# A change to a kernel

A Trainium2 kernel in raw Bass. Each change is traced through the code before it is run; then its result is given, and at the end why.

## The inputs

From the reference program:

~~~python
kernel_name = 'mk_hybrid_d2_jaxref_r8_68a1e7'
~~~

The reference program's inputs, by name, type and shape:

~~~text
L0_attn_a_x: float32 [2, 512, 256]
L0_attn_a_Wq: float32 [256, 2048]
L0_attn_a_Wk: float32 [256, 2048]
L0_attn_a_Wv: float32 [256, 2048]
L0_attn_a_Wo: float32 [2048, 256]
L0_attn_a_betas: float32 [1, 16, 1, 128]
L0_attn_b_Wq: float32 [256, 2048]
L0_attn_b_bq: float32 [2048]
L0_attn_b_Wk: float32 [256, 2048]
L0_attn_b_bk: float32 [2048]
L0_attn_b_Wv: float32 [256, 2048]
L0_attn_b_bv: float32 [2048]
L0_attn_b_Wo: float32 [2048, 256]
L0_attn_b_bo: float32 [256]
L0_ffn_gate_w: float32 [8, 256]
L0_ffn_shared_gate_w: float32 [1, 256]
L0_ffn_shared_gate_up_w: float32 [1408, 256]
L0_ffn_shared_down_w: float32 [256, 704]
L0_ffn_w13: float32 [8, 352, 256]
L0_ffn_w2: float32 [8, 256, 176]
L1_attn_a_Wq: float32 [256, 256]
L1_attn_a_bq: float32 [256]
L1_attn_a_Wk: float32 [64, 256]
L1_attn_a_bk: float32 [64]
L1_attn_a_Wv: float32 [64, 256]
L1_attn_a_bv: float32 [64]
L1_attn_a_Wo: float32 [256, 256]
L1_attn_a_bo: float32 [256]
L1_attn_b_Wq: float32 [256, 256]
L1_attn_b_Wk: float32 [256, 64]
L1_attn_b_Wv: float32 [256, 64]
L1_attn_b_Wout: float32 [256, 256]
L1_ffn_gate_w: float32 [8, 256]
L1_ffn_w1: float32 [8, 256, 352]
L1_ffn_w2: float32 [8, 176, 256]
L1_ffn_sw1: float32 [176, 256]
L1_ffn_sw2: float32 [176, 256]
L1_ffn_sw3: float32 [256, 176]
~~~

## The kernel

This version passes the check below. Parts that the changes do not touch are left out, as marked.

~~~python
from contextlib import ExitStack
import concourse.bass as bass
from concourse import mybir
ALU = mybir.AluOpType
ACT = mybir.ActivationFunctionType
AX = mybir.AxisListType
F32 = mybir.dt.float32
F32R = mybir.dt.float32r
BF16 = mybir.dt.bfloat16
U32 = mybir.dt.uint32
I32 = mybir.dt.int32
P = 128
B, S, D = 2, 512, 256
TOK = B * S
NT = TOK // P
TB = S // P
DC = D // P
HALF = 512
NHALF = TOK // HALF
LN_EPS = 1e-5
NEG = -1e30
N_EXP, TOP_K, INTER = 8, 2, 176
# ... lines 23 to 25 left out
TILES = (TOK * TOP_K + N_EXP * (P - 1)) // P
SH_GATE, SH_UP, SH_DOWN = 0, DC * P, 2 * DC * P
# ... lines 28 to 35 stand in the diff
    return ap.unsqueeze(len(ap.shape)).broadcast_to([*ap.shape, n])
def signals(n):
# ... lines 38 to 40 left out
        self.engine, self.sem, self.n = engine, sem, 0
# ... lines 42 to 61 left out
class Norm:
    def __init__(self, nc, ctx, sem, name, res, banks, xn=None):
        sb = lambda what, shape: ctx.enter_context(nc.sbuf_tensor(f"{name}_{what}", shape, F32))
        self.res, self.banks = res, banks
        self.stats, self.moments = sb("stats", [P, NT, 6]), sb("moments", [P, NT, 2])
        self.var, self.power, self.rstd = sb("var", [P, NT]), sb("power", [P, NT]), sb("rstd", [P, NT])
        self.xn = sb("xn", [P, NT, D]) if xn is None else xn
        self.stats_done, self.moments_done = sem("ln_stats_done"), sem("ln_moments_done")
        self.pool_step, self.rstd_done = sem("ln_pool_step"), sem("ln_rstd_done")
        self.normed, self.turned = sem("ln_normed"), sem("ln_turned")
# ... lines 72 to 110 left out
    def tensor(self, pe):
        for k in range(NHALF * DC):
            h, c = divmod(k, DC)
            pe.wait_ge(self.normed, (h + 1) * TB)
# ... lines 115 to 118 left out
    def scalar(self, act):
        for k in range(NHALF * DC):
            h, c = divmod(k, DC)
            act.wait_ge(self.turned, k + 1)
            act.activation(self.res.xh[:, c, h * HALF:(h + 1) * HALF], self.banks[k],
# ... lines 124 to 144 stand in the diff
        logits_t = sb("logits_t", [P, TOK])
        logits, shifted = sb("logits", [P, NT, GATES]), sb("shifted", [P, NT, N_EXP])
        probs, row_max, row_sum = sb("probs", [P, NT, N_EXP]), sb("row_max", [P, NT]), sb("row_sum", [P, NT])
        gate_exp = sb("gate_exp", [P, NT])
        top8, at8 = sb("top8", [P, NT, 8]), sb("at8", [P, NT, 8], U32)
        at_f = sb("at_f", [P, NT, TOP_K])
        hit = sb("hit", [P, TOP_K, NT, N_EXP])
        hits = sb("hits", [P, NT, N_EXP], BF16)
        token_w = sb("token_w", [P, NT, TOP_K])
        full = sb("full", [P, N_EXP], I32)
        tiles = sb("tiles", [P, N_EXP])
# ... lines 156 to 192 stand in the diff
        block = ctx.enter_context(nc.Block())
# ... lines 194 to 237 stand in the diff
                at = slice(half * HALF, (half + 1) * HALF)
                for c in range(DC):
                    w = slice(column + c * P, column + (c + 1) * P)
# ... lines 241 to 264 stand in the diff
                          start=True, stop=False, skip_group_check=True)
                for t in range(NT):
                    later = NT - t
                    last = pe.matmul(rank_bank[:, (t + 1) * N_EXP:(NT + 1) * N_EXP], ones[:],
# ... lines 269 to 274 stand in the diff
                pe.wait_ge(norm.lo_done, norm.ready(half))
                at = slice(half * HALF, (half + 1) * HALF)
# ... lines 277 to 280 left out
            pe.wait_ge(logits_copied, NHALF)
            for t in range(NT):
# ... lines 283 to 306 stand in the diff
                last.then_inc(xt_ready, 1)
            def expert_up(i):
                pe.wait_ge(xe_done, i + 1)
# ... lines 310 to 316 stand in the diff
                    last = pe.matmul(u_bank[i % 2][:, 0:2 * INTER], xe[:, i % 2, x], expert_of(P, i, w),
                                     start=c == 0, stop=c == DC - 1, skip_group_check=True)
                last.then_inc(u_ready, 1)
            def turn_h(i):
                pe.wait_ge(h_e_done, i + 1)
                if i >= 2:
                    pe.wait_ge(he_done, i - 1)
                else:
                    pe.wait_ge(acc_read, i + 1)
# ... lines 326 to 329 left out
            def expert_down(i):
                pe.wait_ge(he_done, i + 1)
# ... lines 332 to 356 left out
            for i in range(TILES):
# ... lines 358 to 361 left out
                    expert_up(i + 2)
# ... lines 363 to 379 stand in the diff
                               ACT.Copy).then_inc(logits_copied, 1)
            act.wait_ge(shifted_done, 1)
# ... lines 382 to 404 stand in the diff
                act.activation(xe[:, i % 2, :], xt_bank[i % 2][:, 0:D], ACT.Copy).then_inc(xe_done, 1)
            def silu_of(i):
                act.wait_ge(u_ready, i + 1)
# ... lines 408 to 414 stand in the diff
                act.activation(he[0:IHALF, i % 2, :], ht_bank[i % 2][0:IHALF, 0:D], ACT.Copy).then_inc(he_done, 1)
            def y_out(i):
                act.wait_ge(y_ready, i + 1)
# ... lines 418 to 453 stand in the diff
            dve.tensor_tensor(shifted[:], logits[:, :, 0:N_EXP], spread(row_max[:], N_EXP),
                              ALU.subtract).then_inc(shifted_done, 1)
            dve.wait_ge(exp_done, 2 if owner_is_gated else 1)
# ... lines 457 to 465 left out
            then(dve.tensor_copy(at_f[:], at8[:, :, 0:TOP_K]))
            for k in range(TOP_K):
# ... lines 468 to 473 stand in the diff
                then(dve.reciprocal(row_sum[:], row_sum[:]))
                then(dve.tensor_tensor(token_w[:], top8[:, :, 0:TOP_K], spread(row_sum[:], TOP_K), ALU.mult))
            else:
                then(dve.tensor_copy(token_w[:], top8[:, :, 0:TOP_K]))
# ... lines 478 to 544 stand in the diff
GROUPS = HEADS // GROUP
# ... lines 546 to 549 left out
def wide_stage(nc, name, res, t):
    scale = 1.0 / DH ** 0.5
    with ExitStack() as ctx:
        sem = ctx.enter_context(Semaphores(nc, name))
        sb = lambda what, shape, dt=F32: ctx.enter_context(nc.sbuf_tensor(f"{name}_{what}", shape, dt))
        banks = [ctx.enter_context(nc.psum_tensor(f"{name}_bank{i}", [P, HALF], F32)) for i in range(8)]
        acc, s_bank, t_bank, o_bank, fill_bank = banks[:2], banks[2:4], banks[4:6], banks[6], banks[7]
        ring = (*s_bank, *t_bank)
        norm = Norm(nc, ctx, sem, f"{name}_ln", res, [b[:] for b in ring])
        scratch = sb("scratch", [P, 2 * TB, HALF])
# ... lines 560 to 583 left out
        bo_added, acc_read = sem("bo_added"), sem("acc_read")
# ... lines 585 to 600 left out
        def fills_of_step(i, b, h, more):
# ... lines 602 to 605 left out
            mine = [(i + b, 1 - b, kind, f) for kind, f in fills[n * h:n * (h + 1)]]
# ... lines 607 to 660 left out
            def fill(i, b, kind, f, bank):
                both = lambda c, at: (res.xh[:, c, at], res.xl[:, c, at])
                if kind == "k":
                    if f == 0:
                        pe.wait_ge(w_split[0], i + 1)
                    for c in range(DC):
                        last = product(pe, bank[:], weights(0, c, f * DH, DH), both(c, slice(b * S, (b + 1) * S)),
                                       c == 0, c == DC - 1)
                    last.then_inc(k_ready, 1)
                if kind == "q":
                    for j in range(2):
                        sub = slice((2 * f + j) * DH, (2 * f + j + 1) * DH)
                        for c in range(DC):
                            both_batches = tuple(x[:, c, :].rearrange("p (b n) -> p b n", b=B)[:, :, bass.ds(i * P, P)]
                                                 for x in (res.xh, res.xl))
                            last = product(pe, bank[:, j * B * P:(j + 1) * B * P], (wq_hi[:, c, sub], wq_lo[:, c, sub]),
                                           both_batches, j == 0 and c == 0, c == DC - 1)
                    last.then_inc(q_ready, 1)
                if kind == "v":
                    if f == 0:
                        pe.wait_ge(w_split[1], i + 1)
                    for c in range(DC):
                        last = product(pe, bank[:], both(c, slice(b * S + f * P, b * S + (f + 1) * P)),
                                       weights(1, c, 0, WIDE), c == 0, c == DC - 1)
                    last.then_inc(v_ready, 1)
# ... lines 686 to 908 left out
SLOT = P // KV_HEADS
# ... lines 910 to 914 left out
        sem = ctx.enter_context(Semaphores(nc, name))
        sb = lambda what, shape, dt=F32: ctx.enter_context(nc.sbuf_tensor(f"{name}_{what}", shape, dt))
        banks = [ctx.enter_context(nc.psum_tensor(f"{name}_bank{i}", [P, HALF], F32)) for i in range(8)]
        acc, s_bank, t_bank, o_bank = banks[:2], banks[2:5], banks[5:7], banks[7]
        norm = Norm(nc, ctx, sem, f"{name}_ln", res, [b[:] for b in banks[2:6]])
# ... lines 920 to 942 left out
        o_ready, o_hi_done, o_lo_done, out_done, acc_read = (
            sem("o_ready"), sem("o_hi_done"), sem("o_lo_done"), sem("out_done"), sem("acc_read"))
# ... lines 945 to 1210 left out
        sem = ctx.enter_context(Semaphores(nc, name))
        sb = lambda what, shape, dt=F32: ctx.enter_context(nc.sbuf_tensor(f"{name}_{what}", shape, dt))
        banks = [ctx.enter_context(nc.psum_tensor(f"{name}_bank{i}", [P, HALF], F32)) for i in range(8)]
        acc, s_bank, o_bank, sum_bank = banks[:2], banks[2:6], banks[6], banks[7]
        v_bank = (*acc, o_bank, s_bank[2])
        norm = Norm(nc, ctx, sem, f"{name}_ln", res, [b[:] for b in s_bank])
# ... lines 1217 to 1222 left out
        ones = sb("ones", [P, 2])
        raw = sb("raw", [P, 2, S])
# ... lines 1225 to 1250 left out
        o_hi_done, o_lo_done, out_done, acc_read = sem("o_hi_done"), sem("o_lo_done"), sem("out_done"), sem("acc_read")
# ... lines 1252 to 1335 left out
            def spread(b, a, bank):
                if 2 * b + a:
                    pe.wait_ge(rms_applied, 2 * b + a)
                for j in range(TB):
                    last = pe.matmul(bank[:, j * P:(j + 1) * P], rms[:, a, b * TB + j:b * TB + j + 1].broadcast_to([P, P]),
                                     res.ident[:], start=j == 0, stop=True, skip_group_check=True)
                last.then_inc(rms_spread, 1)
# ... lines 1343 to 1537 left out
SEG = 64
# ... lines 1539 to 1544 left out
def recurrent_stage(nc, name, res, t):
    scale = 1.0 / DH ** 0.5
    with ExitStack() as ctx:
        sem = ctx.enter_context(Semaphores(nc, name))
        sb = lambda what, shape, dt=F32: ctx.enter_context(nc.sbuf_tensor(f"{name}_{what}", shape, dt))
        memory_bank = [ctx.enter_context(nc.psum_tensor(f"{name}_memory{b}", [P, 2, HALF], F32)) for b in range(B)]
        work = [ctx.enter_context(nc.psum_tensor(f"{name}_work{i}", [P, HALF], F32)) for i in range(4)]
# ... lines 1552 to 1554 left out
        norm = Norm(nc, ctx, sem, f"{name}_ln", res, [w[:] for w in work],
                    read_nat[:].rearrange("p a b n -> p (a b n)")[:, 0:NT * D].rearrange("p (t d) -> p t d", d=D))
# ... lines 1557 to 1574 left out
        x_reloaded, x_stored, x_back = sem("x_reloaded"), sem("x_stored"), sem("x_back")
# ... lines 1576 to 1590 left out
        O_SLOT = (0, 1, 2, 0)
        o_part = [(t["wa_o"][i:i + 1], O_SLOT[i], 1 + i // 3) for i in range(o_parts)]
        in_slot = (3, 2, 2)
# ... lines 1594 to 1601 left out
        JOBS = [(kind, m) for m in range(CHAINS) for kind in ("v", "q", "turn")]
# ... lines 1603 to 1703 left out
            def fill(G, m, slot, bank, ready):
                b, h = divmod(m, GROUP)
                for c in range(DC):
                    w = slice(c * WIDE + h * DH, c * WIDE + (h + 1) * DH)
                    last = product(pe, bank[:], (w_hi[:, slot, w], w_lo[:, slot, w]),
                                   (res.xh[:, c, batch(b)], res.xl[:, c, batch(b)]), c == 0, c == DC - 1)
                last.then_inc(ready, 1)
# ... lines 1711 to 1909 left out
        def _(dve):
# ... lines 1911 to 1972 left out
            def mix(G, m):
                dve.wait_ge(read_turned, CHAINS * G + m + 1)
                dve.wait_ge(dot_done, signals(CHAINS * G + m + 1))
                halves = lambda ap: ap.rearrange("p (j s n) -> p j s n", s=2, n=SEG)
# ... lines 1977 to 2035 left out
class Residual:
    def __init__(self, nc, ctx):
        sb = lambda what, shape, dt=F32: ctx.enter_context(nc.sbuf_tensor(what, shape, dt))
# ... lines 2039 to 2042 left out
        self.causal = sb("causal", [P, P], BF16)
# ... lines 2044 to 2051 stand in the diff
        block = ctx.enter_context(nc.Block())
        @block.sync
        def _(sp):
# ... lines 2055 to 2063 stand in the diff
            dve.memset(res.zeros[:], 0.0).then_inc(made, 1)
            dve.wait_ge(loaded, 48)
            dve.tensor_copy(res.ident_bf[:], res.ident[:]).then_inc(made, 1)
        @block.gpsimd
        def _(pool):
            pool.wait_ge(made, 1)
            pool.memset(res.causal[:], 0.0).then_inc(made, 1)
            pool.memset(res.zero[:], 0.0).then_inc(made, 1)
            pool.wait_ge(made, 4)
            pool.affine_select(out=res.causal[:], in_=res.causal[:], compare_op=ALU.is_ge, fill=NEG,
                               base=0, pattern=[[-1, P]], channel_multiplier=1).then_inc(made, 1)
            pool.wait_ge(made, 5)
def store_stage(nc, res, out):
    with ExitStack() as ctx:
        stored = ctx.enter_context(nc.semaphore("stored"))
# ... lines 2079 to 2083 left out
STAGES = ['L0_attn_a', 'L0_ffn', 'L0_attn_b', 'L0_ffn', 'L1_attn_a', 'L1_ffn', 'L1_attn_b', 'L1_ffn']
def build_program(nc, t, out, stages=STAGES):
# ... lines 2086 to 2093 stand in the diff
                recurrent_stage(nc, name, res, t)
            if kind == "L0_ffn":
# ... lines 2096 to 2107 left out
    whole = np.zeros((n, P, SH_COLS), np.float32)
    for k in range(n):
        at = slice(k * P, min((k + 1) * P, len(gate)))
# ... lines 2111 to 2117 left out
    whole = np.zeros((N_EXP, P, EXP_COLS), np.float32)
# ... lines 2119 to 2125 left out
    at = 0
# ... lines 2127 to 2130 left out
def routing_layout(np):
    experts, some = np.arange(N_EXP), np.arange(P)
    earlier = (some[:, None] < some[None, :]).astype(np.float32)
# ... lines 2134 to 2141 stand in the diff
    return whole.reshape(*a.shape[:-2], P)
def gqa_layout(np, wq, wk, wv, wo):
# ... lines 2144 to 2193 left out
    half = HD // 2
# ... lines 2195 to 2213 left out
~~~

## The check

Each version is built for the chip and then run in the instruction-level simulator with its race detector on. The run must end, and the outputs must be finite and agree with the reference within bounds. A version can fail by a data race, a semaphore race, a deadlock, NaN or inf, wrong values, a read of memory that it has not written, or a refusal by the build. The simulator fills memory that was never written with NaN and refuses most reads of bytes that still belong to an earlier tile.

## Change 1, to the kernel above

~~~diff
--- before.py
+++ after.py
@@ -28,8 +28,15 @@
 SH_COLS = SH_DOWN + D
 EXP_DOWN = 2 * DC * INTER
 EXP_COLS = EXP_DOWN + 2 * D
-XG_GROUP, XG_RING, Y_RING = 4, 16, 4
-XG_LOADS = -(-TILES // XG_GROUP)
+ROWS = TOP_K * NT
+XG_RING, Y_RING = 8, 4
+AT_ORDER = P
+AT_OWNER = AT_ORDER + 2 * N_EXP * N_EXP
+AT_SLOT = AT_OWNER + TILES * N_EXP
+AT_TILE = AT_SLOT + P
+AT_BLOCK = AT_TILE + TILES
+AT_PART = AT_BLOCK + ROWS
+TABLE_COLS = AT_PART + 1 + TILES
 def f32(ap):
     return ap.bitcast(F32)
 def spread(ap, n):
@@ -124,21 +131,25 @@
                            ACT.Copy).then_inc(self.hi_done, 1)
 def ffn_stage(nc, name, res, shared, experts, gate_w, routing, scratch, owner_is_gated, renormalise):
     n_shared = shared.shape[0]
-    rows_in, rows_out = scratch
+    n_first = n_shared if n_shared < 4 else n_shared - 2
+    x_rows, y_rows = scratch
     with ExitStack() as ctx:
         sem = ctx.enter_context(Semaphores(nc, name))
         sb = lambda what, shape, dt=F32: ctx.enter_context(nc.sbuf_tensor(f"{name}_{what}", shape, dt))
         banks = [ctx.enter_context(nc.psum_tensor(f"{name}_bank{i}", [P, HALF], F32)) for i in range(8)]
         acc, gate_bank, up_bank = banks[:4], (banks[4], banks[6]), (banks[5], banks[7])
-        logit_bank, token_bank, rank_bank = banks[0:2], banks[2], banks[3]
+        logit_bank, token_bank, rank_bank, list_bank = banks[0:2], banks[2], banks[3], banks[0]
         xt_bank, u_bank, ht_bank, y_bank = (banks[4], banks[7]), banks[5:7], banks[0:2], banks[2:4]
         norm = Norm(nc, ctx, sem, f"{name}_ln", res, [b[:] for b in banks[4:8]])
-        raw = sb("raw", [P, 2, SH_COLS])
+        raw = sb("raw", [P, 3, SH_COLS])
         w_hi, w_lo = sb("w_hi", [P, 3, SH_COLS], F32R), sb("w_lo", [P, 3, SH_COLS], F32R)
         e = sb("expert_w", [P, N_EXP, EXP_COLS])
-        tables = sb("routing", [P, P + 2 * N_EXP * N_EXP + TILES * N_EXP])
-        order = tables[:, P:P + 2 * N_EXP * N_EXP].rearrange("p (a e f) -> p a e f", a=2, e=N_EXP)
-        tile_iota = tables[:, P + 2 * N_EXP * N_EXP:].rearrange("p (i e) -> p i e", e=N_EXP)
+        tables = sb("routing", [P, TABLE_COLS])
+        order = tables[:, AT_ORDER:AT_OWNER].rearrange("p (a e f) -> p a e f", a=2, e=N_EXP)
+        tile_of_expert = tables[:, AT_OWNER:AT_SLOT].rearrange("p (i e) -> p i e", e=N_EXP)
+        slot_iota, tile_iota = tables[:, AT_SLOT:AT_TILE], tables[:, AT_TILE:AT_BLOCK]
+        block_id, partition = tables[:, AT_BLOCK:AT_PART], tables[:, AT_PART:AT_PART + 1]
+        spare_row = tables[:, AT_PART + 1:AT_PART + 1 + TILES]
         earlier, ones = sb("earlier", [P, P], BF16), sb("ones", [P, P], BF16)
         gate_raw = sb("gate_raw", [P, DC, P])
         gate_hi, gate_lo = sb("gate_hi", [P, DC, P], F32R), sb("gate_lo", [P, DC, P], F32R)
@@ -156,37 +167,42 @@
         before = sb("before", [P, 2, N_EXP, N_EXP])
         base, upto = sb("base", [P, N_EXP]), sb("upto", [P, N_EXP])
         slot, mine = sb("slot", [P, NT, N_EXP]), sb("mine", [P, TOP_K, NT, N_EXP])
-        position_f, position = sb("position_f", [P, TOP_K, NT]), sb("position", [P, TOP_K, NT], U32)
+        position = sb("position", [P, ROWS])
+        in_tile_int, in_tile, in_slot = sb("in_tile_int", [P, ROWS], I32), sb("in_tile", [P, ROWS]), sb("in_slot", [P, ROWS])
+        slot_hit = sb("slot_hit", [P, ROWS, P], BF16)
+        tile_hit = sb("tile_hit", [P, ROWS, 3, TILES], BF16)
+        row, spare = sb("row", [P, TILES]), sb("spare", [P, TILES])
+        to_row, from_row = sb("to_row", [P, TILES], I32), sb("from_row", [P, TILES], I32)
         passed, owner_f = sb("passed", [P, TILES, N_EXP]), sb("owner_f", [P, TILES])
         owner = sb("owner", [P, TILES], I32)
         silu, h_full = sb("silu", [P, NHALF, HALF]), sb("h_full", [P, NHALF, HALF])
         h_hi, h_lo = sb("h_hi", [P, 2, TOK], F32R), sb("h_lo", [P, 2, TOK], F32R)
         xg = sb("xg", [P, XG_RING, D])
-        yg = xg[:].rearrange("p (t k) d -> p t k d", k=TOP_K)
+        yg = sb("yg", [P, TOP_K, NT, D])
         xe = sb("xe", [P, 2, D])
         silu_e, h_e = sb("silu_e", [P, 2, INTER]), sb("h_e", [P, 2, INTER])
         he = sb("he", [P, 2, 2 * P])
         y = sb("y", [P, Y_RING, D])
-        raw_loaded = [sem("raw_loaded0"), sem("raw_loaded1")]
+        raw_loaded = [sem(f"raw_loaded{i}") for i in range(3)]
         raw_hi_done, raw_lo_done = sem("raw_hi_done"), sem("raw_lo_done")
         w_used = sem("w_used")
-        tables_loaded, ones_made = sem("tables_loaded"), sem("ones_made")
+        tables_loaded, earlier_made = sem("tables_loaded"), sem("earlier_made")
         gate_loaded, gate_hi_done, gate_split = sem("gate_loaded"), sem("gate_hi_done"), sem("gate_split")
         logits_ready, logits_copied, logits_back = sem("logits_ready"), sem("logits_copied"), sem("logits_back")
         shifted_done, exp_done, step = sem("shifted_done"), sem("exp_done"), sem("vector_step")
-        hits_done, ranked = sem("hits_done"), sem("ranked")
-        position_done, owner_done = sem("position_done"), sem("owner_done")
-        scattered = sem("scattered")
+        hits_done, ranked, slot_hit_done, listed = sem("hits_done"), sem("ranked"), sem("slot_hit_done"), sem("listed")
+        rows_known, owner_done = sem("rows_known"), sem("owner_done")
+        x_stored = sem("x_stored")
         gate_ready, up_ready = sem("gate_ready"), sem("up_ready")
         silu_done, h_done, h_hi_done, h_lo_done = sem("silu_done"), sem("h_done"), sem("h_hi_done"), sem("h_lo_done")
         acc_read = sem("acc_read")
-        xg_loaded = [sem(f"xg_loaded{g}") for g in range(XG_LOADS)]
+        xg_loaded = [sem(f"xg_loaded{r}") for r in range(XG_RING)]
         xt_ready, xe_done, e_loaded = sem("xt_ready"), sem("xe_done"), sem("expert_w_loaded")
         u_ready, silu_e_done, h_e_done = sem("u_ready"), sem("silu_e_done"), sem("h_e_done")
         ht_ready, he_done = sem("ht_ready"), sem("he_done")
         y_ready, y_done = sem("y_ready"), sem("y_done")
         y_stored = [sem(f"y_stored{r}") for r in range(Y_RING)]
-        y_back = [sem(f"y_back{t}") for t in range(NT)]
+        y_back = [sem(f"y_back{t}") for t in range(NT // 2)]
         at_once = min(3, n_shared)
         def halves(n):
             return w_hi[:, n % 3, :], w_lo[:, n % 3, :]
@@ -194,44 +210,48 @@
         @block.sync
         def _(sp):
             sp.dma_start(gate_raw[:], gate_w).then_inc(gate_loaded, 16)
-            sp.dma_start(tables[:], routing).then_inc(tables_loaded, 16)
             for n in range(n_shared):
-                if n >= 2:
-                    sp.wait_ge(raw_lo_done, n - 1)
-                sp.dma_start(raw[:, n % 2, :], shared[n]).then_inc(raw_loaded[n % 2], 16)
+                if n >= 3:
+                    sp.wait_ge(raw_lo_done, n - 2)
+                sp.dma_start(raw[:, n % 3, :], shared[n]).then_inc(raw_loaded[n % 3], 16)
+                if n == 0:
+                    sp.dma_start(tables[:], routing).then_inc(tables_loaded, 16)
                 if n == at_once - 1:
                     for one in range(N_EXP):
                         sp.dma_start(e[:, one, :], experts[one]).then_inc(e_loaded, 16)
-            for i in range(TILES):
-                sp.wait_ge(y_done, i + 1)
-                sp.dma_start(rows_out[i * P:(i + 1) * P, :], y[:, i % Y_RING, :]).then_inc(y_stored[i % Y_RING], 16)
+            for r in range(Y_RING):
+                sp.wait_ge(y_stored[r], 16 * len(range(r, TILES, Y_RING)))
+            rows = y_rows[0:ROWS * P, :].rearrange("(k t p) d -> p k t d", k=TOP_K, p=P)
+            for n in range(NT // 2):
+                for k in range(TOP_K):
+                    sp.dma_start(yg[:, k, 2 * n:2 * n + 2, :], rows[:, k, 2 * n:2 * n + 2, :]).then_inc(y_back[n], 16)
         @block.gpsimd
         def _(pool):
             norm.gpsimd(pool)
-            pool.wait_ge(res.rows_cleared, 16)
-            pool.wait_ge(norm.normed, NT)
-            pool.wait_ge(position_done, 1)
-            for t in range(NT):
-                for k in range(TOP_K):
-                    pool.indirect_dma_start(
-                        out=rows_in[:, :], out_offset=bass.IndirectOffsetOnAxis(ap=position[:, k, t:t + 1], axis=0),
-                        in_=norm.xn[:, t, :], in_offset=None).then_inc(scattered, 16)
-            pool.wait_ge(scattered, 16 * NT * TOP_K)
-            for g in range(XG_LOADS):
-                first, last = g * XG_GROUP, min((g + 1) * XG_GROUP, TILES)
-                if first >= XG_RING:
-                    pool.wait_ge(xt_ready, last - XG_RING)
-                at = first % XG_RING
-                pool.dma_start(xg[:, at:at + last - first, :],
-                               rows_in[first * P:last * P, :].rearrange("(i p) d -> p i d", p=P)).then_inc(xg_loaded[g], 16)
-            for r in range(Y_RING):
-                pool.wait_ge(y_stored[r], 16 * len(range(r, TILES, Y_RING)))
-            pool.wait_ge(xt_ready, TILES)
-            for t in range(NT):
-                for k in range(TOP_K):
-                    pool.indirect_dma_start(
-                        out=yg[:, t, k, :], out_offset=None, in_=rows_out[:, :],
-                        in_offset=bass.IndirectOffsetOnAxis(ap=position[:, k, t:t + 1], axis=0)).then_inc(y_back[t], 16)
+            for h in range(NHALF):
+                pool.wait_ge(norm.normed, (h + 1) * TB)
+                pool.dma_start(x_rows[h * HALF:(h + 1) * HALF, :].rearrange("(t p) d -> p t d", p=P),
+                               norm.xn[:, h * TB:(h + 1) * TB, :]).then_inc(x_stored, 16)
+            def gather(i):
+                if i >= XG_RING:
+                    pool.wait_ge(xt_ready, i - XG_RING + 1)
+                pool.indirect_dma_start(
+                    out=xg[:, i % XG_RING, :], out_offset=None, in_=x_rows[:, :],
+                    in_offset=bass.IndirectOffsetOnAxis(ap=from_row[:, i:i + 1].bitcast(U32), axis=0)
+                ).then_inc(xg_loaded[i % XG_RING], 16)
+            def scatter(i):
+                pool.wait_ge(y_done, i + 1)
+                pool.indirect_dma_start(
+                    out=y_rows[:, :], out_offset=bass.IndirectOffsetOnAxis(ap=to_row[:, i:i + 1].bitcast(U32), axis=0),
+                    in_=y[:, i % Y_RING, :], in_offset=None).then_inc(y_stored[i % Y_RING], 16)
+            pool.wait_ge(x_stored, 16 * NHALF)
+            pool.wait_ge(rows_known, 1)
+            for i in range(XG_RING):
+                gather(i)
+            for i in range(TILES):
+                scatter(i)
+                if i + XG_RING < TILES:
+                    gather(i + XG_RING)
         @block.tensor
         def _(pe):
             def fill(bank, column, n, half):
@@ -241,24 +261,26 @@
                     last = product(pe, bank[:], (w_hi[:, n % 3, w], w_lo[:, n % 3, w]),
                                    (res.xh[:, c, at], res.xl[:, c, at]), c == 0, c == DC - 1)
                 return last
-            def up(n):
+            def up(n, half):
                 pe.wait_ge(raw_lo_done, n + 1)
-                for half in range(NHALF):
-                    if n:
-                        pe.wait_ge(silu_done, 2 * n + half - 1)
-                    fill(gate_bank[half], SH_GATE, n, half).then_inc(gate_ready, 1)
-                    if n:
-                        pe.wait_ge(h_done, 2 * n + half - 1)
-                    fill(up_bank[half], SH_UP, n, half).then_inc(up_ready, 1)
-            def down(n):
+                if n:
+                    pe.wait_ge(silu_done, 2 * n + half - 1)
+                fill(gate_bank[half], SH_GATE, n, half).then_inc(gate_ready, 1)
+                if n:
+                    pe.wait_ge(h_done, 2 * n + half - 1)
+                fill(up_bank[half], SH_UP, n, half).then_inc(up_ready, 1)
+            def down(n, last_of_run):
                 pe.wait_ge(h_lo_done, 2 * n + 2)
                 for t in range(NT):
                     at = slice(t * P, (t + 1) * P)
                     last = product(pe, acc[t // 2][:, t % 2 * D:(t % 2 + 1) * D],
                                    (h_hi[:, n % 2, at], h_lo[:, n % 2, at]),
                                    (w_hi[:, n % 3, SH_DOWN:SH_DOWN + D], w_lo[:, n % 3, SH_DOWN:SH_DOWN + D]),
-                                   False, n == n_shared - 1)
+                                   False, last_of_run)
                 last.then_inc(w_used, 1)
+            def clear_acc():
+                for bank in acc:
+                    pe.matmul(bank[:], res.zeros[:, 0:P], res.zeros[:], start=True, stop=False, skip_group_check=True)
             def rank():
                 pe.wait_ge(hits_done, 1)
                 pe.matmul(rank_bank[:, 0:NT * N_EXP], earlier[:], hits[:].rearrange("p t e -> p (t e)"),
@@ -269,6 +291,14 @@
                                      hits[:, t:t + 1, :].broadcast_to([P, later, N_EXP]),
                                      start=False, stop=t == NT - 1, skip_group_check=True)
                 last.then_inc(ranked, 1)
+            def list_rows():
+                for h in range(2):
+                    pe.wait_ge(slot_hit_done, h + 1)
+                    for j in range(h * ROWS // 2, (h + 1) * ROWS // 2):
+                        last = pe.matmul(list_bank[:, 0:3 * TILES], slot_hit[:, j, :],
+                                         tile_hit[:, j, :, :].rearrange("p a i -> p (a i)"),
+                                         start=j == 0, stop=j == ROWS - 1, skip_group_check=True)
+                last.then_inc(listed, 1)
             norm.tensor(pe)
             pe.wait_ge(gate_split, 1)
             for half in range(NHALF):
@@ -283,24 +313,27 @@
                 last = pe.matmul(token_bank[:, t * 16:(t + 1) * 16], logits_t[:, t * P:(t + 1) * P], res.ident[:, 0:16],
                                  start=True, stop=True, skip_group_check=True)
             last.then_inc(logits_back, 1)
-            up(0)
+            pe.wait_ge(earlier_made, 2)
+            up(0, 0)
             rank()
-            up(1)
-            pe.wait_ge(position_done, 1)
-            for bank in acc:
-                pe.matmul(bank[:], res.zeros[:, 0:P], res.zeros[:], start=True, stop=False, skip_group_check=True)
-            down(0)
-            for n in range(2, n_shared):
-                up(n)
-                down(n - 1)
-            down(n_shared - 1)
+            up(0, 1)
+            up(1, 0)
+            up(1, 1)
+            list_rows()
+            pe.wait_ge(rows_known, 1)
+            clear_acc()
+            down(0, False)
+            for n in range(2, n_first):
+                up(n, 0)
+                up(n, 1)
+                down(n - 1, False)
+            down(n_first - 1, True)
             def turn_x(i):
-                if i % XG_GROUP == 0:
-                    pe.wait_ge(xg_loaded[i // XG_GROUP], 16)
+                pe.wait_ge(xg_loaded[i % XG_RING], 16 * (i // XG_RING) + 16)
                 if i >= 2:
                     pe.wait_ge(xe_done, i - 1)
                 else:
-                    pe.wait_ge(h_done, 2 * n_shared)
+                    pe.wait_ge(h_done, 2 * n_first)
                 for c in range(DC):
                     last = pe.transpose(xt_bank[i % 2][:, c * P:(c + 1) * P],
                                         xg[:, i % XG_RING, c * P:(c + 1) * P], res.ident[:])
@@ -310,7 +343,7 @@
                 if i >= 2:
                     pe.wait_ge(h_e_done, i - 1)
                 else:
-                    pe.wait_ge(h_done, 2 * n_shared)
+                    pe.wait_ge(h_done, 2 * n_first)
                 for c in range(DC):
                     x = slice(c * P, (c + 1) * P)
                     w = slice(c * 2 * INTER, (c + 1) * 2 * INTER)
@@ -363,17 +396,32 @@
                 expert_down(i)
                 if i + 1 < TILES:
                     turn_h(i + 1)
+            if n_first < n_shared:
+                pe.wait_ge(xe_done, TILES)
+                pe.wait_ge(h_e_done, TILES)
+                up(n_first, 0)
+                up(n_first, 1)
+                pe.wait_ge(he_done, TILES)
+                pe.wait_ge(y_done, TILES)
+                clear_acc()
+                for n in range(n_first + 1, n_shared):
+                    up(n, 0)
+                    up(n, 1)
+                    down(n - 1, False)
+                down(n_shared - 1, True)
         @block.scalar
         def _(act):
             def high(n):
                 if n >= 3:
                     act.wait_ge(w_used, n - 2)
-                act.wait_ge(raw_loaded[n % 2], 16 * (n // 2) + 16)
-                act.activation(halves(n)[0], raw[:, n % 2, :], ACT.Copy).then_inc(raw_hi_done, 1)
+                act.wait_ge(raw_loaded[n % 3], 16 * (n // 3) + 16)
+                act.activation(halves(n)[0], raw[:, n % 3, :], ACT.Copy).then_inc(raw_hi_done, 1)
             act.wait_ge(gate_loaded, 16)
             act.activation(gate_hi[:], gate_raw[:], ACT.Copy).then_inc(gate_hi_done, 1)
             high(0)
             norm.scalar(act)
+            for n in range(1, at_once):
+                high(n)
             for half in range(NHALF):
                 act.wait_ge(logits_ready, half + 1)
                 act.activation(logits_t[:, half * HALF:(half + 1) * HALF], logit_bank[half][:],
@@ -382,23 +430,23 @@
             act.activation(probs[:], shifted[:], ACT.Exp).then_inc(exp_done, 1)
             if owner_is_gated:
                 act.activation(gate_exp[:], logits[:, :, N_EXP], ACT.Exp, scale=-1.0).then_inc(exp_done, 1)
-            for n in range(1, at_once):
-                high(n)
-            for n in range(n_shared):
-                for half in range(NHALF):
-                    act.wait_ge(gate_ready, 2 * n + half + 1)
-                    if n:
-                        act.wait_ge(h_done, 2 * n + half - 1)
-                    act.activation(silu[:, half, :], gate_bank[half][:], ACT.Silu).then_inc(silu_done, 1)
-                if n >= 2:
-                    act.wait_ge(w_used, n - 1)
-                for half in range(NHALF):
-                    act.wait_ge(h_done, 2 * n + half + 1)
-                    act.activation(h_hi[:, n % 2, half * HALF:(half + 1) * HALF], h_full[:, half, :],
-                                   ACT.Copy).then_inc(h_hi_done, 1)
-                if 1 <= n and n + 2 < n_shared:
-                    high(n + 2)
-            def x_high(i):
+            def shared_run(some):
+                for n in some:
+                    for half in range(NHALF):
+                        act.wait_ge(gate_ready, 2 * n + half + 1)
+                        if n:
+                            act.wait_ge(h_done, 2 * n + half - 1)
+                        act.activation(silu[:, half, :], gate_bank[half][:], ACT.Silu).then_inc(silu_done, 1)
+                    if n >= 2:
+                        act.wait_ge(w_used, n - 1)
+                    for half in range(NHALF):
+                        act.wait_ge(h_done, 2 * n + half + 1)
+                        act.activation(h_hi[:, n % 2, half * HALF:(half + 1) * HALF], h_full[:, half, :],
+                                       ACT.Copy).then_inc(h_hi_done, 1)
+                    if 1 <= n and n + 2 < n_shared:
+                        high(n + 2)
+            shared_run(range(n_first))
+            def x_out(i):
                 act.wait_ge(xt_ready, i + 1)
                 if i >= 2:
                     act.wait_ge(u_ready, i - 1)
@@ -408,7 +456,7 @@
                 if i >= 2:
                     act.wait_ge(h_e_done, i - 1)
                 act.activation(silu_e[:, i % 2, :], u_bank[i % 2][:, 0:INTER], ACT.Silu).then_inc(silu_e_done, 1)
-            def h_high(i):
+            def h_out(i):
                 act.wait_ge(ht_ready, i + 1)
                 if i >= 2:
                     act.wait_ge(y_ready, i - 1)
@@ -418,36 +466,52 @@
                 if i >= Y_RING:
                     act.wait_ge(y_stored[i % Y_RING], 16 * (i // Y_RING))
                 act.activation(y[:, i % Y_RING, :], y_bank[i % 2][:, 0:D], ACT.Copy).then_inc(y_done, 1)
-            x_high(0)
-            x_high(1)
+            x_out(0)
+            x_out(1)
             silu_of(0)
-            x_high(2)
+            x_out(2)
             silu_of(1)
-            h_high(0)
+            h_out(0)
             for i in range(TILES):
                 if i + 3 < TILES:
-                    x_high(i + 3)
+                    x_out(i + 3)
                 if i + 2 < TILES:
                     silu_of(i + 2)
                 y_out(i)
                 if i + 1 < TILES:
-                    h_high(i + 1)
+                    h_out(i + 1)
+            shared_run(range(n_first, n_shared))
         @block.vector
         def _(dve):
             then = Chain(dve, step)
             def low(n):
                 hi, lo = halves(n)
                 dve.wait_ge(raw_hi_done, n + 1)
-                dve.tensor_tensor(lo, raw[:, n % 2, :], f32(hi), ALU.subtract).then_inc(raw_lo_done, 1)
-            dve.memset(ones[:], 1.0)
+                dve.tensor_tensor(lo, raw[:, n % 3, :], f32(hi), ALU.subtract).then_inc(raw_lo_done, 1)
+            def h_of(n, half):
+                dve.wait_ge(silu_done, 2 * n + half + 1)
+                dve.wait_ge(up_ready, 2 * n + half + 1)
+                if n:
+                    dve.wait_ge(h_hi_done, 2 * n + half - 1)
+                    dve.wait_ge(h_lo_done, 2 * n + half - 1)
+                dve.tensor_tensor(h_full[:, half, :], up_bank[half][:], silu[:, half, :], ALU.mult).then_inc(h_done, 1)
+            def h_low(n, half):
+                at = slice(half * HALF, (half + 1) * HALF)
+                dve.wait_ge(h_hi_done, 2 * n + half + 1)
+                dve.wait_ge(h_done, 2 * n + half + 1)
+                dve.tensor_tensor(h_lo[:, n % 2, at], h_full[:, half, :], f32(h_hi[:, n % 2, at]),
+                                  ALU.subtract).then_inc(h_lo_done, 1)
+            dve.memset(ones[:], 1.0).then_inc(earlier_made, 1)
             norm.statistics(dve)
-            dve.wait_ge(tables_loaded, 16)
-            dve.tensor_copy(earlier[:], tables[:, 0:P])
             dve.wait_ge(gate_hi_done, 1)
             dve.tensor_tensor(gate_lo[:], gate_raw[:], f32(gate_hi[:]), ALU.subtract).then_inc(gate_split, 1)
             norm.normalise(dve)
             low(0)
             norm.low_parts(dve)
+            for n in range(1, at_once):
+                low(n)
+            dve.wait_ge(tables_loaded, 16)
+            dve.tensor_copy(earlier[:], tables[:, 0:P]).then_inc(earlier_made, 1)
             dve.wait_ge(logits_back, 1)
             then(dve.tensor_copy(logits[:], token_bank[:, 0:NT * 16].rearrange("p (t g) -> p t g", g=16)[:, :, 0:GATES]))
             then(dve.tensor_reduce(row_max[:], logits[:, :, 0:N_EXP], AX.X, ALU.max))
@@ -468,6 +532,66 @@
                 last = dve.tensor_tensor(hit[:, k, :, :], res.iota[:], spread(at_f[:, :, k], N_EXP), ALU.is_equal)
             then(last)
             dve.tensor_tensor(hits[:], hit[:, 0, :, :], hit[:, 1, :, :], ALU.add).then_inc(hits_done, 1)
+            h_of(0, 0)
+            dve.wait_ge(ranked, 1)
+            then(dve.tensor_scalar(full[:], rank_bank[:, NT * N_EXP:(NT + 1) * N_EXP], float(P - 1), None,
+                                   ALU.add))
+            then(dve.tensor_scalar(full[:], full[:], 7, None, ALU.logical_shift_right))
+            then(dve.tensor_copy(tiles[:], full[:]))
+            then(dve.tensor_tensor(before[:], order, tiles[:].unsqueeze(1).unsqueeze(1).broadcast_to([P, 2, N_EXP, N_EXP]),
+                                   ALU.mult))
+            then(dve.tensor_reduce(base[:], before[:, 0, :, :], AX.X, ALU.add))
+            then(dve.tensor_tensor(slot[:], rank_bank[:, 0:NT * N_EXP].rearrange("p (t e) -> p t e", e=N_EXP),
+                                   base[:].unsqueeze(1).broadcast_to([P, NT, N_EXP]), ALU.add))
+            then(dve.tensor_tensor(mine[:], hit[:], slot[:].unsqueeze(1).broadcast_to([P, TOP_K, NT, N_EXP]), ALU.mult))
+            then(dve.tensor_reduce(position[:].rearrange("p (k t) -> p k t", k=TOP_K), mine[:], AX.X, ALU.add))
+            then(dve.tensor_copy(in_tile_int[:], position[:]))
+            then(dve.tensor_scalar(in_tile_int[:], in_tile_int[:], 7, None, ALU.logical_shift_right))
+            then(dve.tensor_copy(in_tile[:], in_tile_int[:]))
+            dve.scalar_tensor_tensor(in_slot[:], in_tile[:], -float(P), position[:], ALU.mult, ALU.add)
+            then(dve.tensor_tensor(tile_hit[:, :, 2, :], tile_iota.unsqueeze(1).broadcast_to([P, ROWS, TILES]),
+                                   spread(in_tile[:], TILES), ALU.is_equal))
+            dve.tensor_tensor(tile_hit[:, :, 0, :], tile_hit[:, :, 2, :], spread(block_id, TILES), ALU.mult)
+            then(dve.tensor_scalar(tile_hit[:, :, 1, :], tile_hit[:, :, 2, :], partition, None, ALU.mult))
+            for h in range(2):
+                some = slice(h * ROWS // 2, (h + 1) * ROWS // 2)
+                dve.tensor_tensor(slot_hit[:, some, :], slot_iota.unsqueeze(1).broadcast_to([P, ROWS // 2, P]),
+                                  spread(in_slot[:, some], P), ALU.is_equal).then_inc(slot_hit_done, 1)
+            h_of(0, 1)
+            h_low(0, 0)
+            dve.wait_ge(listed, 1)
+            found = list_bank[:, 0:3 * TILES].rearrange("p (a i) -> p a i", a=3)
+            then(dve.tensor_scalar(row[:], found[:, 0, :], float(P), None, ALU.mult))
+            then(dve.tensor_tensor(row[:], row[:], found[:, 1, :], ALU.add))
+            then(dve.tensor_tensor(spare[:], found[:, 2, :], spare_row, ALU.mult))
+            then(dve.tensor_tensor(row[:], row[:], spare[:], ALU.subtract))
+            then(dve.scalar_tensor_tensor(to_row[:], row[:], float(ROWS * P), spare_row, ALU.add, ALU.add))
+            dve.tensor_scalar(from_row[:], to_row[:], TOK - 1, None, ALU.bitwise_and).then_inc(rows_known, 1)
+            h_low(0, 1)
+            then(dve.tensor_reduce(upto[:], before[:, 1, :, :], AX.X, ALU.add))
+            then(dve.tensor_tensor(passed[:], tile_of_expert, upto[:].unsqueeze(1).broadcast_to([P, TILES, N_EXP]),
+                                   ALU.is_ge))
+            then(dve.tensor_reduce(owner_f[:], passed[:], AX.X, ALU.add))
+            dve.tensor_scalar(owner[:], owner_f[:], float(N_EXP - 1), None, ALU.min).then_inc(owner_done, 1)
+            def shared_run(some):
+                for n in some:
+                    for half in range(NHALF):
+                        h_of(n, half)
+                    for half in range(NHALF):
+                        h_low(n, half)
+                    if 1 <= n and n + 2 < n_shared:
+                        low(n + 2)
+            def add_shared(b, run):
+                dve.wait_ge(w_used, run)
+                if owner_is_gated:
+                    for t in (2 * b, 2 * b + 1):
+                        last = dve.scalar_tensor_tensor(res.x[:, t, :], acc[b][:, t % 2 * D:(t % 2 + 1) * D], gate_exp[:, t:t + 1],
+                                                        res.x[:, t, :], ALU.mult, ALU.add)
+                else:
+                    two = res.x[:, 2 * b:2 * b + 2, :]
+                    last = dve.tensor_tensor(two, acc[b][:].rearrange("p (t d) -> p t d", d=D), two, ALU.add)
+                last.then_inc(acc_read, 1)
+            shared_run(range(1, n_first))
             if renormalise:
                 then(dve.tensor_tensor(row_sum[:], top8[:, :, 0], top8[:, :, 1], ALU.add))
                 then(dve.tensor_scalar(row_sum[:], row_sum[:], 1e-20, None, ALU.add))
@@ -478,67 +602,26 @@
             if owner_is_gated:
                 then(dve.tensor_scalar(gate_exp[:], gate_exp[:], 1.0, None, ALU.add))
                 then(dve.reciprocal(gate_exp[:], gate_exp[:]))
-            dve.wait_ge(ranked, 1)
-            then(dve.tensor_scalar(full[:], rank_bank[:, NT * N_EXP:(NT + 1) * N_EXP], float(P - 1), None,
-                                   ALU.add))
-            then(dve.tensor_scalar(full[:], full[:], 7, None, ALU.logical_shift_right))
-            then(dve.tensor_copy(tiles[:], full[:]))
-            then(dve.tensor_tensor(before[:], order[:], tiles[:].unsqueeze(1).unsqueeze(1).broadcast_to([P, 2, N_EXP, N_EXP]),
-                                   ALU.mult))
-            dve.tensor_reduce(upto[:], before[:, 1, :, :], AX.X, ALU.add)
-            then(dve.tensor_reduce(base[:], before[:, 0, :, :], AX.X, ALU.add))
-            then(dve.tensor_tensor(slot[:], rank_bank[:, 0:NT * N_EXP].rearrange("p (t e) -> p t e", e=N_EXP),
-                                   base[:].unsqueeze(1).broadcast_to([P, NT, N_EXP]), ALU.add))
-            then(dve.tensor_tensor(mine[:], hit[:], slot[:].unsqueeze(1).broadcast_to([P, TOP_K, NT, N_EXP]), ALU.mult))
-            then(dve.tensor_reduce(position_f[:], mine[:], AX.X, ALU.add))
-            dve.tensor_copy(position[:], position_f[:]).then_inc(position_done, 1)
-            then(dve.tensor_tensor(passed[:], tile_iota[:], upto[:].unsqueeze(1).broadcast_to([P, TILES, N_EXP]),
-                                   ALU.is_ge))
-            then(dve.tensor_reduce(owner_f[:], passed[:], AX.X, ALU.add))
-            dve.tensor_scalar(owner[:], owner_f[:], float(N_EXP - 1), None, ALU.min).then_inc(owner_done, 1)
-            for n in range(1, at_once):
-                low(n)
-            for n in range(n_shared):
-                for half in range(NHALF):
-                    dve.wait_ge(silu_done, 2 * n + half + 1)
-                    dve.wait_ge(up_ready, 2 * n + half + 1)
-                    if n:
-                        dve.wait_ge(h_hi_done, 2 * n + half - 1)
-                        dve.wait_ge(h_lo_done, 2 * n + half - 1)
-                    dve.tensor_tensor(h_full[:, half, :], up_bank[half][:], silu[:, half, :], ALU.mult).then_inc(h_done, 1)
-                for half in range(NHALF):
-                    at = slice(half * HALF, (half + 1) * HALF)
-                    dve.wait_ge(h_hi_done, 2 * n + half + 1)
-                    dve.wait_ge(h_done, 2 * n + half + 1)
-                    dve.tensor_tensor(h_lo[:, n % 2, at], h_full[:, half, :], f32(h_hi[:, n % 2, at]),
-                                      ALU.subtract).then_inc(h_lo_done, 1)
-                if 1 <= n and n + 2 < n_shared:
-                    low(n + 2)
-            def add_shared(b):
-                dve.wait_ge(w_used, n_shared)
-                if owner_is_gated:
-                    for t in (2 * b, 2 * b + 1):
-                        last = dve.scalar_tensor_tensor(res.x[:, t, :], acc[b][:, t % 2 * D:(t % 2 + 1) * D], gate_exp[:, t:t + 1],
-                                                        res.x[:, t, :], ALU.mult, ALU.add)
-                else:
-                    two = res.x[:, 2 * b:2 * b + 2, :]
-                    last = dve.tensor_tensor(two, acc[b][:].rearrange("p (t d) -> p t d", d=D), two, ALU.add)
-                last.then_inc(acc_read, 1)
-            def h_of(i):
+            def h_of_tile(i):
                 dve.wait_ge(silu_e_done, i + 1)
                 if i >= 2:
                     dve.wait_ge(ht_ready, i - 1)
                 dve.tensor_tensor(h_e[:, i % 2, :], u_bank[i % 2][:, INTER:2 * INTER], silu_e[:, i % 2, :],
                                   ALU.mult).then_inc(h_e_done, 1)
             for b in range(4):
-                add_shared(b)
+                add_shared(b, n_first)
             for i in range(TILES):
-                h_of(i)
+                h_of_tile(i)
             dve.wait_ge(acc_read, 4)
+            if n_first < n_shared:
+                shared_run(range(n_first, n_shared))
+                for b in range(4):
+                    add_shared(b, n_shared)
+                dve.wait_ge(acc_read, 8)
             for t in range(NT):
-                dve.wait_ge(y_back[t], 16 * TOP_K)
+                dve.wait_ge(y_back[t // 2], 16 * TOP_K)
                 for k in range(TOP_K):
-                    then(dve.scalar_tensor_tensor(res.x[:, t, :], yg[:, t, k, :], token_w[:, t, k:k + 1], res.x[:, t, :],
+                    then(dve.scalar_tensor_tensor(res.x[:, t, :], yg[:, k, t, :], token_w[:, t, k:k + 1], res.x[:, t, :],
                                                   ALU.mult, ALU.add))
 HEADS, DH = 16, 128
 GROUP = 4
@@ -2044,8 +2127,7 @@
         self.zeros = sb("zeros", [P, HALF], BF16)
         self.zero = sb("zero", [P, 1])
         self.iota = sb("iota", [P, NT, N_EXP])
-        self.rows_cleared = ctx.enter_context(nc.semaphore("rows_cleared"))
-def load_stage(nc, res, x, consts, rows_in):
+def load_stage(nc, res, x, consts):
     with ExitStack() as ctx:
         loaded = ctx.enter_context(nc.semaphore("start_loaded"))
         made = ctx.enter_context(nc.semaphore("constants_made"))
@@ -2055,9 +2137,6 @@
             sp.dma_start(res.ident[:], consts["ident"]).then_inc(loaded, 16)
             sp.dma_start(res.x[:], x.rearrange("b (t p) d -> p (b t) d", p=P)).then_inc(loaded, 16)
             sp.dma_start(res.iota[:], consts["iota"]).then_inc(loaded, 16)
-            sp.wait_ge(made, 1)
-            sp.dma_start(rows_in.rearrange("(i p) d -> p i d", p=P),
-                         res.zeros[:].bitcast(F32).unsqueeze(1).broadcast_to([P, TILES, D])).then_inc(res.rows_cleared, 16)
             sp.wait_ge(loaded, 48)
         @block.vector
         def _(dve):
@@ -2086,8 +2165,9 @@
     with ExitStack() as ctx:
         res = Residual(nc, ctx)
         t = {**t, "x_mid": nc.dram_tensor("x_mid", (B, S, D), F32, kind="Internal").ap()}
-        rows = [nc.dram_tensor(f"expert_rows_{way}", (TILES * P, D), F32, kind="Internal").ap() for way in ("in", "out")]
-        load_stage(nc, res, t["x"], t, rows[0])
+        rows = [nc.dram_tensor("normed_rows", (TOK, D), F32, kind="Internal").ap(),
+                nc.dram_tensor("expert_rows", ((ROWS + TILES) * P, D), F32, kind="Internal").ap()]
+        load_stage(nc, res, t["x"], t)
         for n, kind in enumerate(stages):
             name = f"s{n}"
             if kind == "L0_attn_a":
@@ -2134,8 +2214,11 @@
     base = P * (experts[None, :] < experts[:, None])
     upto = experts[None, :] <= experts[:, None]
     tiles = np.repeat(np.arange(TILES), N_EXP)
-    row = np.concatenate([base.ravel(), upto.ravel(), tiles]).astype(np.float32)
-    return np.concatenate([earlier, np.broadcast_to(row, (P, len(row)))], 1)
+    row = np.concatenate([base.ravel(), upto.ravel(), tiles, some, np.arange(TILES),
+                          np.arange(ROWS) - ROWS]).astype(np.float32)
+    partition = some[:, None].astype(np.float32)
+    return np.concatenate([earlier, np.broadcast_to(row, (P, len(row))), partition,
+                           partition + P * np.arange(TILES, dtype=np.float32)], 1)
 def slots(np, a):
     whole = np.zeros((*a.shape[:-2], KV_HEADS, SLOT), a.dtype)
     whole[..., :HD] = a
~~~

### Trace

1. The diff, in order.
 - Constants: `ROWS`, `XG_RING` 8, and the `AT_*` columns of the table.
 - Setup: `list_bank = banks[0]`; a third `raw` slot; a wider `tables`; new index buffers; `yg` gets its own memory.
 - Semaphores: `raw_loaded` x3, `earlier_made`, `slot_hit_done`, `listed`, `rows_known`, `x_stored`, `xg_loaded` x8, `y_back` x4.
 - sync: raw loads three deep, then plain loads of `yg`. gpsimd: a store of `xn`, gathers per tile, scatters per tile.
 - tensor: `up(n, half)`, `list_rows`, `clear_acc`, a second shared run. scalar: `high` moved, `shared_run`. vector: index work interleaved with `h_of` and `h_low`, two `add_shared` passes.
 - Start: clearing of rows removed, DRAM tensors resized. Host: `routing_layout` extended.

2. Table columns. TILES = (2048 + 1016)//128 = 23 and ROWS = 16. AT_ORDER 128, AT_OWNER 256, AT_SLOT 440, AT_TILE 568, AT_BLOCK 591, AT_PART 607, TABLE_COLS 631. The host gives 128 + 64 + 64 + 184 + 128 + 23 + 16 + 1 + 23 = 631, in the same order.

3. Index arithmetic. For an occupied slot, one (j, p) hits: `found` = (j-16, p, 1). `row` = (j-16)*128 + p - s, with s = `spare_row` = p' + 128i. `to_row` = row + 2048 + s = 128j + p. For a spare slot it is 2048 + s, below 39*128 = 4992, the rows allocated. `from_row` = `to_row` & 1023 gives 128t + p since j = 8k + t; a spare slot gives a valid token row. Nothing unwritten is gathered, so the removed clearing is not missed. Values -16..-1, 0..127 and 0/1 are exact in bf16, and each sum has at most one nonzero term.

4. Operands of the list. `slot_hit[:, j, :]` is [128,128] and `tile_hit[:, j]` flattens to 3*23 = 69 columns; both bf16. Output 69 fp32 lies in one bank, with `start` only at j = 0. Each DVE read of `found` takes one PSUM input. The bitwise op runs I32 to I32 with an integer immediate, as the shift by 7 does.

5. Is bank 0 free at `list_rows`? ScalarE's read of `logit_bank[0]` is covered by `pe.wait_ge(logits_copied, NHALF)`. `clear_acc` follows `pe.wait_ge(rows_known, 1)`, which comes after DVE's last reads of banks 0, 2 and 3, each fenced by `then`.

6. Are same-engine reads on DVE ordered? `in_slot` has no `then` of its own; the two `then` instructions after it are waited on before `slot_hit` reads it. VectorE is strict FIFO with a drain between operations, and a wait on a later instruction's semaphore therefore covers it. `tile_hit[..., 2, :]` is fenced before both reads. Plane 0 precedes plane 1's `then`, and both precede `slot_hit_done`. `to_row` is fenced before `from_row`, so `rows_known` covers both for gpsimd.

7. First interleave, a cycle? PE: up(0,0), rank, up(0,1), up(1,0), up(1,1), list_rows. DVE: hits_done, h_of(0,0), ranked, slot_hit, h_of(0,1), h_low(0,0), listed. up(0,0) needs `raw_lo_done` 1 and `earlier_made` 2, both made before `logits_back` is awaited. h_of(0,0) needs silu_done 1 from gate_ready 1. up(1,0) needs silu_done 1 and h_done 1; up(1,1) needs 2 and 2, and h_of(0,1) stands before the `listed` wait. h_low(0,0) needs h_hi_done 1, which ScalarE gives after silus 1 and 2; up(0,1) does not wait on it. After `rows_known`, h_low(0,1) gives h_lo_done 2 and down(0) starts. The order closes.

8. Raw ring. Load 3 into slot 0 waits raw_lo_done 1, that is low(0). `high(3)` waits raw_loaded[0] at 16*1+16 = 32. Load 3 cannot be in flight with load 0, since low(0) followed it. Expert loads are issued at n = at_once-1, ahead of any such wait. `high(1)` and `high(2)` go to fresh weight slots, with matching `low` in DVE order.

9. `x_rows`. Both half stores follow normed 4 and 8; gathers wait x_stored 32, the full total of both. Later stages rewrite the rows only after every gather was consumed through `turn_x`.

10. Gather ring. gather(8) waits xt_ready 1, so tile 0 is transposed; gather(22) waits 15. `turn_x(8)` waits xg_loaded[0] >= 32; the earlier 16 was awaited by turn_x(0) before gather(8) was issued, so increments do not mix. Could pool block? scatter(0) waits y_done 1 with tiles 0 to 7 already gathered; ScalarE runs about three tiles ahead, so gather(i+8) is issued in time.

11. `y`. y_out(4) waits y_stored[0] >= 16, scatter(0); y_out(22) waits y_stored[2] >= 80, five scatters (2, 6, 10, 14, 18). Destinations of scatters are distinct rows, including the spares, so duplicates do not arise. sync waits 96, 96, 96, 80 for counts 6, 6, 6, 5 before reading. All 2048 rows are written, as each token is hit twice.

12. `y_back[n]` takes two DMAs, and DVE waits for the full 32 at `t // 2`. `yg` is [P, k, t, d] on both sides. It no longer aliases `xg`, so the removed wait `xt_ready, TILES` guards nothing now.

13. Split run. With n_shared = 4, n_first = 2: high(3) runs at n = 1 after w_used 1; low(3) matches. The second up(2, ·) on banks 4..7 waits xe_done and h_e_done at 23, which cover all readers of `xt_bank` and `u_bank`. `clear_acc` waits he_done 23 and y_done 23, the readers of banks 0..3. ScalarE at n = 2 waits w_used 1 for `h_hi` slot 0. up(3,1) needs silu_done 6 and h_done 6, the latter produced by tile-free DVE order after `h_of_tile(22)`. down(3) gives w_used 4, which add_shared awaits. The second pass over `res.x` follows `acc_read` 4, the expert additions follow 8. For n_shared below 4 the second run is skipped everywhere consistently.

14. Experts' start: `turn_x(0)` and `expert_up(0)` wait h_done 2*n_first, whose last reads cover gate and up banks. `turn_h` waits acc_read 1 and 2. The wait of `expert_down` before banks 2 and 3 is in omitted lines; its text is unchanged, and acc_read 3 and 4 still mean the same.

15. Space. Growth is about 3072 + 764 + 4096 + 2208 + 8192 + 500, near 19 KB. The stage's total is near 156 KB plus about 27 KB of residual buffers, roughly 183 KB against about 208 KiB.

16. Start block. `made` still counts 1 and 1 from DVE and 2 from pool, so `pool.wait_ge(made, 4)` is reached; the sync wait removed served only the clearing.

17. Weighing. No fault was found. The riskiest new access is PE's reuse of bank 0, first for the list and then as accumulator, closed by `pe.wait_ge(rows_known, 1)`; next is the second run on banks 4..7, closed by `pe.wait_ge(h_e_done, TILES)`. The residual risk lies in omitted lines. A pass is forecast.

Verdict before the run: it passes the check (chance of passing: 85 in 100).

### Result

The version passed the check. It also gave the right result on a Trainium2 chip.

## Why change 1 passed

A near version failed with a data race:

~~~text
RaceCondition: Single-core race (core 0)
WRITE(expert_rows) without proper synchronization with prior op WRITE(expert_rows) that updates s1_y_stored2 to 16, but this WRITE only waited on s1_y_stored2 >= 0. Both are SDMA packets (numbered per (queue, engine) ring, over the whole run, in the order their producers registered them): prior is packet #14 on SWDGE queue 0 (qPoolDynamic) engine 0; current is packet #20 on SWDGE queue 0 (qPoolDynamic) engine 0: same ring (engine 0), but no packet from #14 up to (not including) #20 carries DMB or WB, and a bit on the later packet itself orders nothing before it. Remedy: DMB or WB on the earlie [cut]
[cut]
~~~

From that version to this one:

~~~diff
--- before.py
+++ after.py
@@ -37,5 +37,5 @@
 AT_BLOCK = AT_TILE + TILES
 AT_PART = AT_BLOCK + ROWS
-TABLE_COLS = AT_PART + 2
+TABLE_COLS = AT_PART + 1 + TILES
 def f32(ap):
     return ap.bitcast(F32)
@@ -150,5 +150,5 @@
         slot_iota, tile_iota = tables[:, AT_SLOT:AT_TILE], tables[:, AT_TILE:AT_BLOCK]
         block_id, partition = tables[:, AT_BLOCK:AT_PART], tables[:, AT_PART:AT_PART + 1]
-        spare_row = tables[:, AT_PART + 1:AT_PART + 2]
+        spare_row = tables[:, AT_PART + 1:AT_PART + 1 + TILES]
         earlier, ones = sb("earlier", [P, P], BF16), sb("ones", [P, P], BF16)
         gate_raw = sb("gate_raw", [P, DC, P])
@@ -564,7 +564,7 @@
             then(dve.tensor_scalar(row[:], found[:, 0, :], float(P), None, ALU.mult))
             then(dve.tensor_tensor(row[:], row[:], found[:, 1, :], ALU.add))
-            then(dve.tensor_scalar(spare[:], found[:, 2, :], partition, None, ALU.mult))
+            then(dve.tensor_tensor(spare[:], found[:, 2, :], spare_row, ALU.mult))
             then(dve.tensor_tensor(row[:], row[:], spare[:], ALU.subtract))
-            then(dve.tensor_scalar(to_row[:], row[:], spare_row, None, ALU.add))
+            then(dve.scalar_tensor_tensor(to_row[:], row[:], float(ROWS * P), spare_row, ALU.add, ALU.add))
             dve.tensor_scalar(from_row[:], to_row[:], TOK - 1, None, ALU.bitwise_and).then_inc(rows_known, 1)
             h_low(0, 1)
@@ -2167,5 +2167,5 @@
         t = {**t, "x_mid": nc.dram_tensor("x_mid", (B, S, D), F32, kind="Internal").ap()}
         rows = [nc.dram_tensor("normed_rows", (TOK, D), F32, kind="Internal").ap(),
-                nc.dram_tensor("expert_rows", (ROWS * P + P, D), F32, kind="Internal").ap()]
+                nc.dram_tensor("expert_rows", ((ROWS + TILES) * P, D), F32, kind="Internal").ap()]
         load_stage(nc, res, t["x"], t)
         for n, kind in enumerate(stages):
@@ -2218,5 +2218,6 @@
                           np.arange(ROWS) - ROWS]).astype(np.float32)
     partition = some[:, None].astype(np.float32)
-    return np.concatenate([earlier, np.broadcast_to(row, (P, len(row))), partition, ROWS * P + partition], 1)
+    return np.concatenate([earlier, np.broadcast_to(row, (P, len(row))), partition,
+                           partition + P * np.arange(TILES, dtype=np.float32)], 1)
 def slots(np, a):
     whole = np.zeros((*a.shape[:-2], KV_HEADS, SLOT), a.dtype)
~~~

The place most exposed is `y_rows`. `scatter(i)` waits only `y_done`, never an earlier scatter. Up to four can be in flight until `y_out` waits `y_stored[i % Y_RING]`, so their target rows must differ.

Occupied slots go to 128j + p, below 2048. Spare slots have zero in all three `found` planes, so `to_row` becomes `float(ROWS * P)` plus `spare_row`. The host now builds that as `partition + P * np.arange(TILES, dtype=np.float32)`: 2048 + p + 128i, distinct in every tile and at most 4991. `((ROWS + TILES) * P, D)` allocates 4992 rows.

In the near version `spare_row` was one column, `ROWS * P + partition`. Spare slots at the same p in any two tiles shared a row. The message reports two unordered writes of `expert_rows`, the earlier one raising `s1_y_stored2` to 16, which is `scatter(2)`. The later one is likely among scatters 3 to 5, since `y_out(6)` already waits for that 16; the message does not name it.

The deciding rule is in the Trainium skill, page "DMA: Bandwidth & Descriptors": a shared queue or engine does not order two DMAs, and the ordering a kernel author has is a wait on the completion semaphore. The message agrees: the two packets share one ring, no barrier bit (DMB or WB) stands between them, and the later write waited only for `s1_y_stored2 >= 0`. `yg` reads only rows below `ROWS * P`, so by the code the shared rows' contents were never used; what the near version gives on a chip is not run.

The trace in hindsight. The forecast was right. Steps 3 and 11 decided it: a spare slot goes to "2048 + s, below 39*128 = 4992", with s = p' + 128i, and the scatters' rows are distinct "including the spares". That is exactly what the near version lacked. Step 17 ranked bank 0 and the second run as riskiest and did not name the scatter rows.

Step 14 rested on omitted lines for the wait before banks 2 and 3. Step 13 assumed `n_shared` 4, a value not printed, and step 15 estimated its total. The passing result shows that none of these made the simulator's check fail, though it confirms neither the value of `n_shared` nor the estimated total; the separate chip run gave the right result.

To carry over. When a change makes per-tile indirect scatters that overlap in flight, check that the padding slots of different tiles also target different rows, or that a completion wait orders them, even if nobody reads those rows.
